# A change to a kernel

A Trainium2 kernel in raw Bass. Each change is traced through the code before it is run; then its result is given, and at the end why.

## The inputs

From the reference program:

~~~python
kernel_name = 'mk_hybrid_d1_jaxref_r8_6d8276'
~~~

The reference program's inputs, by name, type and shape:

~~~text
L0_attn_a_x: float32 [4, 1024, 256]
L0_attn_a_W_rvk: float32 [768, 256]
L0_attn_a_W_out: float32 [256, 256]
L0_attn_a_time_decay: float32 [256]
L0_attn_a_time_first: float32 [256]
L0_attn_b_wq: float32 [256, 256]
L0_attn_b_bq: float32 [256]
L0_attn_b_wk: float32 [256, 256]
L0_attn_b_bk: float32 [256]
L0_attn_b_wv: float32 [256, 256]
L0_attn_b_bv: float32 [256]
L0_attn_b_wg: float32 [256, 256]
L0_attn_b_bg: float32 [256]
L0_attn_b_wo: float32 [256, 256]
L0_attn_b_bo: float32 [256]
L0_attn_b_gn_w: float32 [256]
L0_attn_b_gn_b: float32 [256]
L0_attn_b_gamma: float32 [16]
L0_ffn_router_w: float32 [256, 64]
L0_ffn_router_bias: float32 [64]
L0_ffn_wg: float32 [64, 256, 64]
L0_ffn_wu: float32 [64, 256, 64]
L0_ffn_wd: float32 [64, 64, 256]
L0_ffn_swg: float32 [2, 256, 256]
L0_ffn_swu: float32 [2, 256, 256]
L0_ffn_swd: float32 [2, 256, 256]
~~~

## The kernel

This version passes the check below. Parts that the changes do not touch are left out, as marked.

~~~python
from contextlib import ExitStack
import concourse.bass as bass
from concourse import mybir
P = 128
F32 = mybir.dt.float32
BF16 = mybir.dt.bfloat16
I32 = mybir.dt.int32
U32 = mybir.dt.uint32
ALU = mybir.AluOpType
ACT = mybir.ActivationFunctionType
AX_X = mybir.AxisListType.X
EPS = 1e-5
# ... lines 13 to 42 left out
class Chain:
    def __init__(self, engine, sem, per_turn=0, turn=0, before=0):
        self.engine, self.sem, self.n = engine, sem, 0
        self.base = per_turn * turn + before
# ... lines 47 to 58 left out
def time_mix(nc, k, x, w_rvk, w_out, time_decay, time_first):
    B, T, C = x.shape
    TB = T // P
    CH = C // P
    N = 512
    BLK = N // P
    HALVES = B * T // N
    UNITS = HALVES * CH
    RING = 4
# ... lines 68 to 75 left out
    first = arena.take(CH)
# ... lines 77 to 102 left out
    with ExitStack() as ctx:
        sem = Sems(nc, ctx, "mix")
# ... lines 105 to 107 left out
        def sums(engine, steps, n):
            b, h, c = place(n)
            i, before = n % RING, slice(h * N, (h + 1) * N)
            engine.wait_ge(sem("pq_ready"), n + 1)
            engine.wait_ge(sem("exp1"), n + 1)
            engine.tensor_tensor(num[:, i, :], wa[:, i, :], p[:, b % 2, c, before], ALU.mult)
            steps.step(engine.tensor_tensor(wa[:, i, :], wa[:, i, :], q[:, b % 2, c, before], ALU.mult))
# ... lines 115 to 129 left out
        def _(act):
            act.dma_start(decay, time_decay.rearrange("(h p) -> p h", p=P), allow_slow_non_contiguous=True)\
                .then_inc(sem("tm"), 16)
            act.dma_start(first, time_first.rearrange("(h p) -> p h", p=P), allow_slow_non_contiguous=True)\
# ... lines 134 to 261 left out
        def _(dve):
# ... lines 263 to 270 left out
            def leads():
# ... lines 272 to 275 left out
                steps.link(dve.tensor_tensor(lead, first, decay, ALU.subtract))
# ... lines 277 to 289 left out
            def differences(n):
                _, h, c = place(n)
                before, after = slice(h * N, (h + 1) * N), slice(h * N + 1, (h + 1) * N + 1)
# ... lines 293 to 296 left out
                dve.scalar_tensor_tensor(delta[:, n % RING, :], pk[:, :], decay[:, c:c + 1], o[:, c, before],
# ... lines 298 to 316 left out
                for j in range(2):
                    dve.wait_ge(sem("op_full"), 2 * g + j + 1)
                    tiles = k.res[:, BLK * g + 2 * j:BLK * g + 2 * j + 2, :]
                    dve.tensor_tensor(tiles, tiles, banks[j][:, :].rearrange("p (j c) -> p j c", c=C), ALU.add)\
                        .then_inc(sem("op_read"), 1)
            statistics(0)
            leads()
            statistics(1)
            statistics(2)
            differences(0)
            for n in range(UNITS + 4):
                if n + 1 < UNITS:
                    differences(n + 1)
                if n % 2 == 1 and (n + 5) // 2 < HALVES:
                    statistics((n + 5) // 2)
                if n < UNITS:
                    states(n)
                if n % 2 == 1 and n >= 5:
                    add_output((n - 5) // 2)
                if 2 <= n < UNITS + 2:
                    outputs(n - 2)
                if n == UNITS - 1:
                    sums(dve, steps, n).then_inc(sem("last_sums"), 1)
            dve.wait_ge(sem("op_read"), 2 * HALVES)
class Slots:
    TAIL = 8
    NOWHERE = 32768
    def __init__(self, nc, tokens, width, experts, choices):
        self.tiles = tokens * choices // P + experts
        self.pairs = tokens * choices
        assert self.pairs <= self.NOWHERE
        self.x = [nc.dram_tensor(f"slots_x{turn}", (self.tiles * P, width + tail), F32, kind="Internal").ap()
                  for turn, tail in ((1, 0), (2, self.TAIL))]
        self.y = nc.dram_tensor("slots_y", (self.tiles * P, width), F32, kind="Internal").ap()
        self.y_of = nc.dram_tensor("pairs_y", (self.pairs, width), F32, kind="Internal").ap()
        self.expert = nc.dram_tensor("slots_expert", (self.tiles,), I32, kind="Internal").ap()
class Choices:
    def __init__(self, k, sem, ring, transfers, first=0):
        self.k, self.sem, self.ring, self.transfers, self.first = k, sem, ring, transfers, first
        self.G, self.K = ring.shape[1], ring.shape[2]
# ... lines 357 to 367 stand in the diff
            pool.indirect_dma_start(out=self.ring[:, t % self.G, i, :], in_=self.k.slots.y, out_offset=None,
                                    in_offset=bass.IndirectOffsetOnAxis(ap=self.k.slot[:, t, i:i + 1], axis=0))\
                .then_inc(self.sem(f"in{t % self.G}_{i % 2}"), 16)
    def load(self, sp, t):
        self.free(sp, t)
        rows = self.k.slots.y_of.rearrange("(t p i) d -> t p i d", p=P, i=self.K)
        sp.dma_start(self.ring[:, t % self.G], rows[t]).then_inc(self.sem(f"in{t % self.G}_0"), 16)
    def add_pair(self, dve, pair, turn, place):
        for i in range(self.K):
            self.add_part(dve, pair, turn, place, i)
    def add_part(self, dve, pair, turn, place, i):
        k = self.k
        for j in range(2):
            if i == 0:
                for parity in range(min(self.transfers, 2)):
                    transfers = self.transfers // 2 if self.transfers > 1 else 1
                    dve.wait_ge(self.sem(f"in{place + j}_{parity}"), 16 * transfers * turn + 16 * transfers)
            else:
                dve.wait_ge(self.sem("added"), 2 * self.K * (pair - self.first // 2) + 2 * i + j - 1)
            tile = one_tile(k.res, 2 * pair + j)
            weight = k.gate[:, bass.ds(2 * pair + j, 1), i:i + 1].rearrange("p o i -> p (o i)")
            dve.scalar_tensor_tensor(tile, self.ring[:, place + j, i, :], weight, tile, ALU.mult, ALU.add)\
                .then_inc(self.sem("added"), 1)
    def settled(self, dve, pairs):
        dve.wait_ge(self.sem("added"), 2 * self.K * (pairs - self.first // 2))
def experts(nc, k, phase, turn, scatters, early, sum_tiles, router_w, router_bias, w_gu, w_d, sw_gu, sw_d, out=None):
    NT, D = k.res.shape[1], k.res.shape[2]
    E = router_w.shape[1]
    F = w_d.shape[1]
    K = 4
    KH = D // P
    BLK = 4
    N = BLK * P
    NB = NT // BLK
    SH = sw_d.shape[0] // P
    NX = k.slots.tiles
    slots = k.slots
    x_slots = slots.x[scatters]
    FB = early
    FFN_LATER = range(FB, NB)
    W = x_slots.shape[1]
# ... lines 409 to 420 left out
    ends = arena.take(NB, E)
# ... lines 422 to 431 left out
    rstd = arena.take(NB, BLK)
    offset = arena.take(NB, BLK)
# ... lines 434 to 452 left out
    tile_expert_i = arena.take(2).bitcast(I32)
    sd = arena.take(SH, D)
    rw = arena.take(KH, E)
    bias = arena.take(BLK, E)
    stats = arena.take(BLK, 6)
    moments = arena.take(NB, BLK, 2)
    best = arena.take(BLK, 8)
    which = arena.take(BLK, 8).bitcast(U32)
    choices_of = arena.take(BLK, K)
    xnt += [arena.take(KH, N) for _ in range(TRING - 1)]
    sg = arena.take(2, N)
    sht = arena.take(HRING, N)
    assert arena.at <= k.ZERO_AT
    arena.at = at_experts
    XRING, XTRING, YRING, RING = (8, 2, 4, 8) if scatters else (5, 3, 4, 8)
    HTRING = 3 if scatters else 4
    xin = arena.take(XRING, 2, W)
    xt = arena.take(XTRING, 2 * KH * P)
    weights = arena.take(3, 2, KH, 2 * F)
    sig = arena.take(2, 2 * P)
    ht = arena.take(HTRING, 2 * P)
    wd_pair = arena.take(HTRING, D)
    ytile = arena.take(YRING, 2, D)
    if scatters:
        every_expert = arena.take(NX).bitcast(I32)
        hits = arena.take(4, K)
        target = arena.take(4)
        goes_to = every_expert
    elif out is None:
        assert arena.at <= k.ZERO_AT + 64
    G = 8
    if sum_tiles:
        arena.at = 0
        chosen_y = arena.take(G, K, D)
        late_sgu = arena.take(KH, 2 * SH * P)
        late_sd = arena.take(SH, D)
        late_xn = arena.take(max(len(FFN_LATER), 1), BLK, D)
        late_xnt = arena.take(2, KH * N).rearrange("p r (h n) -> p r h n", n=N)
        GRING, LATE_HRING = 3, 2 * SH
        late_sg = arena.take(GRING, N)
        late_sht = arena.take(LATE_HRING, N)
# ... lines 494 to 499 stand in the diff
        sem = Sems(nc, ctx, phase)
        wide = [ctx.enter_context(nc.psum_tensor(f"{phase}_wide{i}", [P, 2, N], F32)) for i in range(2)]
        narrow = [ctx.enter_context(nc.psum_tensor(f"{phase}_narrow{i}", [P, N], F32)) for i in range(4)]
        tp = narrow[0][:, :]
        down_ps = narrow[1][:, :].rearrange("p (j d) -> p j d", d=D)
        lg = narrow[2][:, 0:BLK * E].rearrange("p (j e) -> p j e", e=E)
        ranks = narrow[3][:, :].rearrange("p (j e) -> p j e", e=E)
        gate_ps = [wide[i][:, 0, :] for i in range(2)]
        up_ps = [wide[i][:, 1, :] for i in range(2)]
        def tp_of(n, h):
            return narrow[1][:, :] if n == 0 and h else tp
        handed = {"slots": sem("slots_handed"), "y": sem("y_handed")}
        def hand_over(engine, what):
            engine.sem_inc(handed[what], 1)
            engine.wait_ge(handed[what], 5)
        def route_sync(sp):
            sp.dma_start(rw, router_w.rearrange("(h p) n -> p h n", p=P)).then_inc(sem("rw"), 16)
            for j in range(BLK):
                sp.dma_start(bias[:, j, :], router_bias.rearrange("(o e) -> o e", o=1).to_broadcast([P, E]))\
                    .then_inc(sem("rw"), 16)
            sp.dma_start(sgu, sw_gu.rearrange("(h p) n -> p h n", p=P)).then_inc(sem("shared_w"), 16)
            sp.dma_start(sd, sw_d.rearrange("(j p) n -> p j n", p=P)).then_inc(sem("shared_w"), 16)
            sp.dma_start(wgu, w_gu.rearrange("(h p) e n -> p h e n", p=P)).then_inc(sem("wgu"), 16)
            def load_down(first, end):
                sp.dma_start(wd[0:F, first:end], w_d[first:end].rearrange("e f d -> f e d")).then_inc(k.wd_in, 16)
            assert XN_END % D == 0 and SGU_END % D == 0
            for n in range(NB):
                if n == NB - 2:
                    sp.wait_ge(sem("tile_expert"), 1)
                    sp.dma_start(slots.expert.rearrange("(p j) -> p j", j=2), tile_expert_i[0:NX // 2])\
                        .then_inc(sem("expert_out"), 16)
                    sp.wait_ge(sem("expert_out"), 16)
                    sp.dma_start(expert_row[0:1], slots.expert.rearrange("(o n) -> o n", o=1)).then_inc(sem("expert_in"), 16)
                if n == NB - 1:
                    sp.wait_ge(sem("gu_full"), SH * FB)
                    load_down(XN_END // D, SGU_END // D)
                    sp.wait_ge(sem("picks_done"), NB)
                    load_down(SGU_END // D, E)
                if n < NB - 1:
                    sp.wait_ge(sem(f"landed{n}"), LANDED)
                    load_down(BLK * n * W // D, BLK * (n + 1) * W // D)
            sp.wait_ge(sem("expert_in"), 16)
            sp.wait_ge(sem("wgu"), 16)
            hand_over(sp, "slots")
        def route_tensor(pe):
            def transposes(n, h):
                pe.wait_ge(sem("xn_done"), BLK * (n + 1))
                if n:
                    pe.wait_ge(sem("tp_read"), KH * n + h)
                for j in range(BLK):
                    last = pe.transpose(tp_of(n, h)[:, j * P:(j + 1) * P], xn[:, BLK * n + j, h * P:(h + 1) * P],
                                        k.ident[:, :])
                last.then_inc(sem("tp_full"), 1)
            def logits(n):
                pe.wait_ge(sem("tp_read"), KH * (n + 1))
                if n:
                    pe.wait_ge(sem("lg_copied"), n)
                for j in range(BLK):
                    for h in range(KH):
                        last = pe.matmul(lg[:, j, :], xnt[n % TRING][:, h, j * P:(j + 1) * P], rw[:, h, :],
                                         start=h == 0, stop=h == KH - 1)
                last.then_inc(sem("lg_full"), 1)
            def rank(n):
                pe.wait_ge(sem("chosen_ready"), n + 1)
                if n:
                    pe.wait_ge(sem("ranks_read"), n)
                pe.matmul(ranks[:, 0:BLK, :], k.tri_bf[:, :], chosen[:, :], start=True, stop=False, skip_group_check=True)
                for back in range(1, BLK):
                    pe.matmul(ranks[:, back:BLK, :], k.ones_bf[:, :], chosen[:, 0:(BLK - back) * E],
                              start=False, stop=back == BLK - 1, skip_group_check=True)
                for j in range(BLK):
                    last = pe.matmul(ranks[:, BLK, :], k.ones_bf[:, :], chosen[:, j * E:(j + 1) * E],
                                     start=j == 0, stop=j == BLK - 1, skip_group_check=True)
                last.then_inc(sem("ranked"), 1)
            def gate_up(n, j):
                q = SH * n + j
                pe.wait_ge(sem("tp_read"), KH * (n + 1))
                if q >= 2:
                    pe.wait_ge(sem("sht_ready"), q - 1)
                for bank, at in ((gate_ps[q % 2], j * P), (up_ps[q % 2], (SH + j) * P)):
                    for h in range(KH):
                        last = pe.matmul(bank[:, :], sgu[:, h, at:at + P], xnt[n % TRING][:, h, :],
                                         start=h == 0, stop=h == KH - 1)
# ... lines 583 to 610 left out
            for n in range(FB):
                a = n + AHEAD
                gate_up(n, 2)
                if a < NB:
                    transposes(a, 0)
                gate_up(n, 3)
                if a < NB:
# ... lines 618 to 620 left out
                if a < NB:
# ... lines 622 to 625 left out
                if a < NB:
                    rank(a)
                down(n, 1)
            pe.wait_ge(sem("tp_full"), KH * NB)
            pe.wait_ge(sem("lg_full"), NB)
            pe.wait_ge(sem("ranked"), NB)
# ... lines 632 to 634 left out
        def route_scalar(act):
# ... lines 636 to 674 left out
            for n in range(FB):
                a = n + AHEAD
                silu(n, 2)
                if a < NB:
                    keep_transposes(a, 0)
                silu(n, 3)
                if a < NB:
                    keep_transposes(a, 1)
                if n + 1 < FB:
                    silu(n + 1, 0)
                if a < NB:
                    keep_logits(a)
                if n + 1 < FB:
                    silu(n + 1, 1)
                if a + 1 < NB:
                    normalise(a + 1)
            act.preload_act_table(ACT.Exp)
            act.wait_ge(sem("gates_shifted"), 1)
            act.activation(gate, gate, ACT.Exp).then_inc(sem("gate_exps"), 1)
            act.wait_ge(sem("xn_done"), BLK * NB)
            act.wait_ge(sem("tp_read"), KH * NB)
            act.wait_ge(sem("lg_copied"), NB)
            act.wait_ge(sem("sg_ready"), SH * FB)
            act.wait_ge(sem("gate_exps"), 1)
            hand_over(act, "slots")
        def route_gpsimd(pool):
            pool.iota(tile_no[0:NX // 2], [[P, 2]], base=0, channel_multiplier=2 * P,
                      allow_small_or_imprecise_dtypes=True).then_inc(sem("tables"), 1)
            powers = Chain(pool, sem("power_steps"))
            def power(first, end):
                pool.wait_ge(sem("var_ready"), end)
                powers.link(pool.tensor_tensor(rstd[:, first:end], rstd[:, first:end],
                                               k.minus_half[:, 0:BLK * (end - first)].rearrange("p (n j) -> p n j", j=BLK),
                                               ALU.pow))
                pool.tensor_tensor(offset[:, first:end], offset[:, first:end], rstd[:, first:end], ALU.mult)\
                    .then_inc(sem("moments_ready"), end - first)
            if scatters:
                pool.iota(xn[:, :, D + K:D + 2 * K], [[K * P, NT], [1, K]], base=-slots.NOWHERE, channel_multiplier=K,
                          allow_small_or_imprecise_dtypes=True).then_inc(sem("tables"), 1)
            power(0, 1)
            power(1, 2)
            power(2, 5)
            pool.wait_ge(k.slots_zeroed, 16 * k.ZEROINGS * (1 + scatters))
            pool.wait_ge(sem("tables"), 2 if scatters else 1)
            for n in range(NB):
                pool.wait_ge(sem("xn_done"), BLK * (n + 1))
                pool.wait_ge(sem("slots_ready"), n + 1)
# ... lines 722 to 727 stand in the diff
                if n == 1:
                    power(5, 8)
            pool.wait_ge(sem("moments_ready"), NB)
            hand_over(pool, "slots")
        def route_vector(dve):
            steps = Chain(dve, sem("steps"))
            def statistics(n):
                for j in range(BLK):
                    steps.step(dve.bn_stats(stats[:, j, :], k.res[:, BLK * n + j, :]))
                steps.settled()
                for j in range(BLK):
                    steps.step(dve.bn_aggr(moments[:, n, j], stats[:, j, :]))
                steps.settled()
                steps.step(dve.tensor_scalar(rstd[:, n], moments[:, n, :, 1], EPS, None, ALU.add))
                steps.link(dve.tensor_scalar(offset[:, n], moments[:, n, :, 0], -1.0, None, ALU.mult))
                dve.sem_inc(sem("var_ready"), 1)
            def normalise_first(first):
                dve.wait_ge(sem("moments_ready"), 1)
                for j in range(first, BLK):
                    dve.tensor_scalar(xn[:, j, 0:D], k.res[:, j, :], rstd[:, 0, j:j + 1], offset[:, 0, j:j + 1],
                                      ALU.mult, ALU.add).then_inc(sem("xn_done"), 1)
            def choose(n):
                hots = hot[n % LRING]
                by_choice = hots.rearrange("p (t i) e -> p t i e", i=K)
                sums = chosen.rearrange("p (t e) -> p t e", e=E)
                dve.wait_ge(sem("lg_full"), n + 1)
                steps.link(dve.tensor_tensor(biased, lg[:, :, :], bias, ALU.add))
                dve.sem_inc(sem("lg_biased"), 1)
                for j in range(BLK):
                    steps.step(dve.max(best[:, j, :], biased[:, j, :]))
                steps.settled()
                for j in range(BLK):
                    steps.step(dve.max_index(which[:, j, :], best[:, j, :], biased[:, j, :]))
                steps.settled()
                choice = xn[:, BLK * n:BLK * (n + 1), D:D + K] if scatters else choices_of
                steps.link(dve.tensor_copy(choice, which[:, :, 0:K]))
                steps.link(dve.tensor_tensor(by_choice,
                                             k.iota64[:, 0:E].unsqueeze(1).unsqueeze(1).to_broadcast([P, BLK, K, E]),
                                             choice.unsqueeze(3).to_broadcast([P, BLK, K, E]), ALU.is_equal))
                steps.link(dve.tensor_tensor(sums, by_choice[:, :, 0, :], by_choice[:, :, 1, :], ALU.add))
                for i in range(2, K):
                    steps.link(dve.tensor_tensor(sums, sums, by_choice[:, :, i, :], ALU.add))
                dve.sem_inc(sem("chosen_ready"), 1)
# ... lines 771 to 832 left out
            def name_pages():
                HALF = NX // 2
                passed = picked.rearrange("p t e -> p (t e)")[0:HALF, 0:NB * E]
# ... lines 836 to 861 left out
            for n in range(FB):
# ... lines 863 to 866 left out
                if a <= NB:
# ... lines 868 to 871 left out
                if a < NB:
# ... lines 873 to 876 left out
                if a < NB:
                    slots_of(a)
                if a == NB - 1:
                    name_pages()
            add_down(FB - 1, 1)
            steps.link(dve.tensor_reduce(gate_max, gate, AX_X, ALU.max))
            steps.link(dve.tensor_tensor(gate, gate, gate_max.unsqueeze(2).to_broadcast([P, NT, K]), ALU.subtract))
            dve.sem_inc(sem("gates_shifted"), 1)
            dve.wait_ge(sem("gate_exps"), 1)
            steps.link(dve.tensor_reduce(gate_sum, gate, AX_X, ALU.add))
            steps.link(dve.reciprocal(gate_sum, gate_sum))
            steps.link(dve.tensor_tensor(gate, gate, gate_sum.unsqueeze(2).to_broadcast([P, NT, K]), ALU.mult))
            dve.wait_ge(sem("sht_ready"), SH * FB)
            dve.wait_ge(sem("down_read"), 2 * FB)
            hand_over(dve, "slots")
        def exp_sem(name):
            return sem("exp_" + name)
        xt_ps, h_ps, y_ps = narrow[0:2], narrow[2:4], wide
        x_v = x_slots.rearrange("(s p t) d -> s p t d", p=P, t=2)
        y_v = slots.y.rearrange("(s p t) d -> s p t d", p=P, t=2)
        NP = NX // 2
        HIDDEN, DOWN = 2, 4
        Y_LANDED = 32 if scatters else 16
        assert NP % RING == 0
        def load_experts(engine, held, first):
            row = expert_row[0:1, 2 * first:2 * (first + RING)]
            _, values = nc.values_load_multi_w_load_instructions(
                row, engines=[engine], min_val=0, max_val=E - 1,
                skip_runtime_bounds_check_because="tile_expert is an index below 64 by its mask")
            for at in range(RING):
                held[first + at] = values[2 * at:2 * at + 2]
        def copy_weights(engine, expert, n, j):
            return engine.tensor_copy(weights[:, n % 3, j], wgu[:, :, bass.ds(expert, 1), :].rearrange("p h o n -> p h (o n)"))
        def down_of(expert):
            return wd[0:F, bass.ds(expert, 1), :].rearrange("p o n -> p (o n)")
        def experts_sync(sp):
            def load(n):
                if n >= XRING:
                    sp.wait_ge(exp_sem("xt_full"), n - XRING + 1)
                    if scatters:
                        sp.wait_ge(exp_sem("targets"), (n - XRING) // 2 + 1)
                sp.dma_start(xin[:, n % XRING], x_v[n]).then_inc(exp_sem(f"x_in{n % XRING}"), 16)
            def store(n):
                sp.wait_ge(exp_sem("y_kept"), n + 1)
                sp.dma_start(y_v[n], ytile[:, n % YRING]).then_inc(exp_sem(f"y_out{n % YRING}"), 16)
            sp.wait_ge(sem(f"landed{NB - 1}"), LANDED)
            load(0)
            load(1)
            if scatters:
                sp.dma_start(every_expert, slots.expert.rearrange("(o n) -> o n", o=1).to_broadcast([P, NX]))\
                    .then_inc(exp_sem("every_expert"), 16)
            for n in range(2, XRING):
                load(n)
            first, end = BLK * (NB - 1) * W // D, BLK * NB * W // D
            sp.dma_start(wd[0:F, first:end], w_d[first:end].rearrange("e f d -> f e d")).then_inc(k.wd_in, 16)
            if scatters:
                for n in range(XRING, NP):
                    load(n)
            else:
                for s in range(NP + DOWN):
                    if s + XRING < NP:
                        load(s + XRING)
                    if s >= DOWN:
                        store(s - DOWN)
            hand_over(sp, "y")
        def experts_tensor(pe):
            def transposes(n):
                pe.wait_ge(exp_sem(f"x_in{n % XRING}"), 16 * (n // XRING + 1))
                if n >= 2:
                    pe.wait_ge(exp_sem("xt_read"), n - 1)
                for j in range(2):
                    for h in range(KH):
                        last = pe.transpose(xt_ps[n % 2][:, (j * KH + h) * P:(j * KH + h + 1) * P],
                                            xin[:, n % XRING, j, h * P:(h + 1) * P], k.ident[:, :])
                last.then_inc(exp_sem("xt_full"), 1)
            def hidden(n):
                pe.wait_ge(exp_sem("weights_ready"), 2 * (n + 1))
                pe.wait_ge(exp_sem("xt_read"), n + 1)
                if n >= 2:
                    pe.wait_ge(exp_sem("ht_ready"), n - 1)
                for j in range(2):
                    for h in range(KH):
                        last = pe.matmul(h_ps[n % 2][:, j * P:(j + 1) * P], weights[:, n % 3, j, h, :],
                                         xt[:, n % XTRING, (j * KH + h) * P:(j * KH + h + 1) * P],
                                         start=h == 0, stop=h == KH - 1)
                last.then_inc(exp_sem("h_full"), 1)
            def down(n):
                pe.wait_ge(exp_sem("ht_ready"), n + 1)
                for j in range(2):
# ... lines 966 to 986 left out
            pe.wait_ge(exp_sem("y_full"), NP)
            hand_over(pe, "y")
        def experts_scalar(act):
            act.preload_act_table(ACT.Silu)
            held = {}
            load_experts(mybir.EngineType.Activation, held, 0)
            def keep_xt(n):
                act.wait_ge(exp_sem("xt_full"), n + 1)
                if n >= XTRING:
                    act.wait_ge(exp_sem("h_full"), n - XTRING + 1)
                act.activation(xt[:, n % XTRING], xt_ps[n % 2][:, :], ACT.Copy).then_inc(exp_sem("xt_read"), 1)
            def silu(n):
                act.wait_ge(exp_sem("h_full"), n + 1)
                if n >= 2:
                    act.wait_ge(exp_sem("ht_ready"), n - 1)
                act.activation(sig[F:2 * F, n % 2], h_ps[n % 2][0:F, 0:2 * P], ACT.Silu).then_inc(exp_sem("sig_ready"), 1)
            def stage_down(n):
                if n == 0:
                    act.wait_ge(k.wd_in, 16 * WD_LOADS * turn)
                if n and n % RING == 0:
                    load_experts(mybir.EngineType.Activation, held, n)
                if n >= HTRING:
                    act.wait_ge(exp_sem("y_full"), n - HTRING + 1)
                for j in range(0 if scatters else 1, 2):
                    act.activation(wd_pair[j * F:(j + 1) * F, n % HTRING, :], down_of(held[n][j]), ACT.Copy)\
                        .then_inc(exp_sem(f"wd_ready{j}"), 1)
            for s in range(NP + HIDDEN):
                if s < NP:
                    keep_xt(s)
                if s >= HIDDEN:
                    silu(s - HIDDEN)
                    stage_down(s - HIDDEN)
            act.wait_ge(exp_sem("xt_read"), NP)
            act.wait_ge(exp_sem("sig_ready"), NP)
            act.wait_ge(exp_sem("wd_ready1"), NP)
            if scatters:
                act.wait_ge(exp_sem("wd_ready0"), NP)
            hand_over(act, "y")
        def experts_gpsimd(pool):
            if scatters:
                for n in range(NP):
# ... lines 1028 to 1033 stand in the diff
                            oob_is_err=False, out_offset=bass.IndirectOffsetOnAxis(
                                ap=goes_to[:, 2 * n + j:2 * n + j + 1], axis=0))\
                            .then_inc(exp_sem(f"y_out{n % YRING}"), 16)
                hand_over(pool, "y")
                return
            held = {}
            def gate_up(n):
                if n % RING == 0:
                    load_experts(mybir.EngineType.Pool, held, n)
                if n >= 3:
                    pool.wait_ge(exp_sem("h_full"), n - 2)
                for j in range(2):
                    copy_weights(pool, held[n][j], n, j).then_inc(exp_sem("weights_ready"), 1)
            def stage_down(n):
                if n == 0:
                    pool.wait_ge(k.wd_in, 16 * WD_LOADS * turn)
                if n >= HTRING:
                    pool.wait_ge(exp_sem("y_full"), n - HTRING + 1)
                pool.tensor_copy(wd_pair[0:F, n % HTRING, :], down_of(held[n][0])).then_inc(exp_sem("wd_ready0"), 1)
            for s in range(NP + HIDDEN):
                if s < NP:
                    gate_up(s)
                if s >= HIDDEN:
                    stage_down(s - HIDDEN)
            pool.wait_ge(exp_sem("weights_ready"), 2 * NP)
            pool.wait_ge(exp_sem("wd_ready0"), NP)
            hand_over(pool, "y")
        def experts_vector(dve):
            held = {}
            steps = Chain(dve, exp_sem("target_steps"))
            def gate_up(n):
                if n % RING == 0:
                    load_experts(mybir.EngineType.DVE, held, n)
                if n >= 3:
                    dve.wait_ge(exp_sem("h_full"), n - 2)
                for j in range(2):
                    copy_weights(dve, held[n][j], n, j).then_inc(exp_sem("weights_ready"), 1)
            def find_targets(n):
                for i in range(2):
                    dve.wait_ge(exp_sem(f"x_in{(n + i) % XRING}"), 16 * ((n + i) // XRING + 1))
                tails = xin[:, n % XRING:n % XRING + 2, :, D:].rearrange("p s t d -> p (s t) d")
# ... lines 1075 to 1089 left out
            def keep_y(n):
                dve.wait_ge(exp_sem("y_full"), n + 1)
                if n >= YRING:
                    dve.wait_ge(exp_sem(f"y_out{n % YRING}"), Y_LANDED * (n // YRING))
                dve.tensor_copy(ytile[:, n % YRING], y_ps[n % 2][:, :, 0:D]).then_inc(exp_sem("y_kept"), 1)
# ... lines 1095 to 1118 left out
        choices = Choices(k, sum_sem, chosen_y, 1 if scatters else K)
# ... lines 1120 to 1122 left out
        def sum_sync(sp):
# ... lines 1124 to 1126 left out
            if scatters:
                for place in range(YRING):
                    sp.wait_ge(exp_sem(f"y_out{place}"), Y_LANDED * NP // YRING)
                for t in range(sum_tiles):
                    choices.load(sp, t)
            if out is not None:
                view = out.rearrange("b (t p) c -> p (b t) c", p=P)
                for n in range(NB):
# ... lines 1135 to 1137 left out
                sp.wait_ge(sum_sem("stored"), 16 * NB)
# ... lines 1139 to 1189 left out
            def normalise(m):
                n = FB + m
                for j in range(BLK):
                    last = act.activation(late_xn[:, m, j, :], k.res[:, BLK * n + j, :], ACT.Identity,
                                          bias=offset[:, n, j:j + 1], scale=rstd[:, n, j:j + 1])
                last.then_inc(sum_sem("xn_done"), 1)
            def keep_transposes(m, h):
                act.wait_ge(sum_sem("tp_full"), KH * m + h + 1)
                if m >= 2:
                    act.wait_ge(sum_sem("gu_full"), SH * (m - 1))
                act.activation(late_xnt[:, m % 2, h, :], tp[:, :], ACT.Copy).then_inc(sum_sem("tp_read"), 1)
            def silu(q):
                act.wait_ge(sum_sem("gu_full"), q + 1)
                if q >= GRING:
                    act.wait_ge(sum_sem("sht_ready"), q - GRING + 1)
                act.activation(late_sg[:, q % GRING, :], late_gate_ps[q % GRING][:, :], ACT.Silu).then_inc(sum_sem("sg_ready"), 1)
            normalise(0)
            for m in range(1, LATE):
                if m <= 2:
                    keep_transposes(m - 1, 0)
                    keep_transposes(m - 1, 1)
                normalise(m)
            if LATE <= 2:
                keep_transposes(LATE - 1, 0)
                keep_transposes(LATE - 1, 1)
            for q in range(SH):
                silu(q)
            for m in range(LATE):
                if m + 1 < LATE:
                    silu(SH * (m + 1))
                    silu(SH * (m + 1) + 1)
                if m + 2 < LATE:
                    keep_transposes(m + 2, 0)
                if m + 1 < LATE:
                    silu(SH * (m + 1) + 2)
                    silu(SH * (m + 1) + 3)
                if m + 2 < LATE:
                    keep_transposes(m + 2, 1)
        def sum_gpsimd(pool):
            if not scatters:
# ... lines 1230 to 1236 stand in the diff
                if q >= LATE_HRING:
                    dve.wait_ge(sum_sem("down_full"), 2 * ((q - LATE_HRING) // SH + 1))
                dve.tensor_tensor(late_sht[:, q % LATE_HRING, :], late_sg[:, q % GRING, :], late_up_ps[q % GRING][:, :], ALU.mult)\
                    .then_inc(sum_sem("sht_ready"), 1)
            def add_choices(pair):
                if pair >= PAIRS * FB:
                    dve.wait_ge(sum_sem("down_read"), pair - PAIRS * FB + 1)
                choices.add_pair(dve, pair, 2 * pair // G, 2 * pair % G)
            def add_down(m, half):
                dve.wait_ge(sum_sem("down_full"), 2 * m + half + 1)
                at = BLK * (FB + m) + 2 * half
                tiles = k.res[:, at:at + 2, :]
                dve.tensor_tensor(tiles, tiles, down_ps[:, :, :], ALU.add).then_inc(sum_sem("down_read"), 1)
            assert FB == 6 and PAIRS == 2
            if scatters:
                for pair in range(SUMMED):
                    add_choices(pair)
                    if 1 <= pair <= SH * LATE:
                        multiply(pair - 1)
                    if pair == 6:
                        add_down(0, 0)
                    if 9 <= pair <= 11:
                        add_down((pair - 8) // 2, (pair - 8) % 2)
            else:
                assert SUMMED == 4
                add_choices(0)
                multiply(0)
                multiply(1)
                add_choices(1)
                for q in range(2, 6):
                    multiply(q)
                add_choices(2)
                add_down(0, 0)
                multiply(6)
                multiply(7)
                add_choices(3)
                add_down(0, 1)
                for half in range(2):
                    add_down(1, half)
        block = ctx.enter_context(nc.Block())
# ... lines 1277 to 1301 left out
def retention(nc, k, w_qk, w_vg, w_o, b_q, b_k, b_vg, b_o, gn_w, gn_b, gamma, batches, zeroes):
    B = batches
    NT, D = k.res.shape[1], k.res.shape[2]
    TB = NT // B
# ... lines 1306 to 1310 left out
    BLK = 4
    N = BLK * P
# ... lines 1313 to 1349 left out
    W = 3 * P + 1
# ... lines 1351 to 1365 left out
    with ExitStack() as ctx:
        sem = Sems(nc, ctx, "ret")
        choices = Choices(k, sem, chosen_y, k.gate.shape[2], first=TB)
# ... lines 1369 to 1381 left out
        def tp_project(b, h, first):
            return h if first else H + TP_TURN * (b - 1) + TB + h
# ... lines 1384 to 1395 left out
        def _(sp):
# ... lines 1397 to 1427 left out
            for pair in range(TB // 2, PAIRS) if zeroes else ():
                sp.wait_ge(sem("added"), 2 * choices.K * (pair + 1 - TB // 2))
# ... lines 1430 to 1432 left out
        def _(pe):
            def transpose_x(b, h, first=False):
                pe.wait_ge(sem("tp_read"), tp_project(b, h, first) + 1)
# ... lines 1436 to 1527 left out
            for h in range(H):
                transpose_x(0, h, first=True)
# ... lines 1530 to 1557 left out
        def _(act):
# ... lines 1559 to 1567 left out
            def copy_xt(b, h, first=False):
                act.wait_ge(sem("tp_full"), tp_project(b, h, first) + 1)
# ... lines 1570 to 1572 left out
                act.wait_ge(sem("tp_read"), tp_project(b, h, first) + 2)
# ... lines 1574 to 1612 left out
            for h in range(H):
                normalise(0, h)
                copy_xt(0, h, first=True)
# ... lines 1616 to 1645 left out
        def _(pool):
            thirds = values.rearrange("p t g (s d) -> p (t g) s d", d=DH)
            pool.memset(thirds[:, :, 1, :], 0.0).then_inc(sem("values_cleared"), 1)
            pool.memset(blocks, 1.0).then_inc(sem("blocks"), 1)
            pool.memset(reverse, 0.0).then_inc(sem("reverse"), 1)
            pool.wait_ge(sem("reverse"), 1)
            pool.affine_select(out=reverse, in_=reverse, compare_op=ALU.not_equal, fill=1.0, base=1 - P,
                               pattern=[[1, P]], channel_multiplier=1).then_inc(sem("reverse"), 1)
            pool.wait_ge(sem("blocks"), 1)
            cells = blocks.rearrange("p (a b) -> p a b", b=DH)
            pool.affine_select(out=cells, in_=cells, compare_op=ALU.is_ge, fill=0.0, base=0,
                               pattern=[[-DH, HC], [0, DH]], channel_multiplier=1).then_inc(sem("blocks"), 1)
            pool.wait_ge(sem("blocks"), 2)
            pool.affine_select(out=cells, in_=cells, compare_op=ALU.is_ge, fill=0.0, base=DH - 1,
                               pattern=[[DH, HC], [0, DH]], channel_multiplier=-1).then_inc(sem("blocks"), 1)
            powers_made = Chain(pool, sem("power_steps"))
            def layernorm_power(n):
                pool.wait_ge(sem("var_ready"), n + 1)
                powers_made.link(pool.tensor_tensor(rstd, rstd, k.minus_half[:, 0:BLK], ALU.pow))
                pool.tensor_tensor(offset, offset, rstd, ALU.mult).then_inc(sem("rstd_ready"), 1)
            def decay_k(b, h):
                pool.wait_ge(sem("pjt_read"), pjt_project(b, h) + 2 * CH)
                for c in range(CH):
                    k4 = kt[:, c, h * N:(h + 1) * N].rearrange("p (j n) -> p j n", n=P)
                    s4 = kst[:, c, h * N:(h + 1) * N].rearrange("p (j n) -> p j n", n=P)
                    pool.tensor_tensor(s4, k4, k_decay[:, c, :].unsqueeze(1).to_broadcast([P, BLK, P]), ALU.mult)\
                        .then_inc(sem("kst_ready"), 1)
            def decay_q(b, h):
                pool.wait_ge(sem("pjt_read"), pjt_project(b, h) + CH)
                for c in range(CH):
                    q4 = qst[:, c, h * N:(h + 1) * N].rearrange("p (j n) -> p j n", n=P)
                    pool.tensor_tensor(q4, q4, q_decay[:, c, :].unsqueeze(1).to_broadcast([P, BLK, P]), ALU.mult)\
                        .then_inc(sem("qst_ready"), 1)
            def add_output_bias(b):
                pool.wait_ge(sem("choices_added"), b + 1)
                tiles = k.res[:, bass.ds(TB * b, TB), :]
                pool.tensor_tensor(tiles, tiles, bias_o.unsqueeze(1).to_broadcast([P, TB, D]), ALU.add)\
                    .then_inc(sem("bias_added"), 1)
            def group_power(b):
                pool.wait_ge(sem("group_var"), b + 1)
                pool.tensor_tensor(group_scale, group_scale, k.minus_half[:, 0:CH], ALU.pow)\
                    .then_inc(sem("group_rstd"), 1)
            layernorm_power(0)
# ... lines 1689 to 1695 stand in the diff
            decay_q(0, 0)
            gather(1, [2, 3])
            decay_k(0, 1)
            decay_q(0, 1)
            pool.wait_ge(sem("blocks"), 3)
            pool.wait_ge(sem("w_o"), 16 * LOADS)
            add_output_bias(0)
            layernorm_power(H)
            gather(1, [4, 5, 6])
            for b in range(B - 1):
                more = b + 2 < B
                gather(b + 1, [7])
                if more:
                    gather(b + 2, range(5))
                layernorm_power(H * (b + 1) + 1)
                decay_k(b + 1, 0)
                add_output_bias(b + 1)
                if more:
                    gather(b + 2, [5])
                    layernorm_power(H * (b + 2))
                group_power(b)
                if more:
                    gather(b + 2, [6])
                pool.wait_ge(sem("gated"), CH * (b + 1))
                decay_q(b + 1, 0)
                decay_k(b + 1, 1)
                decay_q(b + 1, 1)
            group_power(B - 1)
        @block.vector
        def _(dve):
            dve.sem_inc(sem("tp_read"), 1)
            dve.sem_inc(sem("rt_read"), 1)
            dve.sem_inc(sem("up_read"), 1)
            dve.sem_inc(sem("pjv_read"), 2)
            def statistics(b, h, first=False):
                if not first:
                    choices.settled(dve, TB // 2 * b + BLK // 2 * (h + 1))
                if not first or h:
                    dve.wait_ge(sem("xn_ready"), TB * b + BLK * h)
                steps = Chain(dve, sem("ln_steps"), (2 * BLK + 2) * H, b, (2 * BLK + 2) * h)
# ... lines 1736 to 1746 left out
            def add_choices(b, pair):
                choices.add_pair(dve, TB // 2 * b + pair, TB // G * (b - 1) + 2 * pair // G, 2 * pair % G)
# ... lines 1749 to 1825 left out
            statistics(0, 0, first=True)
# ... lines 1827 to 1846 left out
            statistics(0, 1, first=True)
# ... lines 1848 to 1941 left out
def kernel(**inputs):
# ... lines 1943 to 1947 left out
    D = g[a + "x"].shape[-1]
# ... lines 1949 to 1980 left out
~~~

## The check

Each version is built for the chip and then run in the instruction-level simulator with its race detector on. The run must end, and the outputs must be finite and agree with the reference within bounds. A version can fail by a data race, a semaphore race, a deadlock, NaN or inf, wrong values, a read of memory that it has not written, or a refusal by the build. The simulator fills memory that was never written with NaN and refuses most reads of bytes that still belong to an earlier tile. The race detector takes semaphore waits and drains, with what follows from them, as order. Queue order serves between TensorE's matmuls and transposes, except in the row-tile case below; on another engine it does not order a compute instruction's write after an earlier compute instruction's read, whatever the distance. It also counts as data races, when nothing orders them, two engines on one PSUM bank and 32-partition quadrant, reads included; two matmuls from different row tiles of one tiling mode into one bank and quadrant; and two Pool instructions in which different Q7 cores both read or both write the same 16 partitions, the cores being counted from each operand's start partition. A wait on an engine's compute instruction covers its earlier compute instructions. Most reads of SBUF or PSUM bytes last written under another tensor's name are refused, padding included.

## Change 1, to the kernel above

~~~diff
--- before.py
+++ after.py
@@ -357,11 +357,11 @@
     def free(self, engine, t):
         if t - self.first >= self.G:
             engine.wait_ge(self.sem("added"), 2 * self.K * ((t - self.first - self.G) // 2 + 1))
-    def gather(self, pool, t, apart=False):
+    def gather(self, pool, t, under_way):
         self.free(pool, t)
         for i in range(self.K):
-            before = self.K * (t - self.first) + i - 2
-            if apart and before >= 0:
+            before = self.K * (t - self.first) + i - under_way
+            if before >= 0:
                 turn, place = divmod(before // self.K, self.G)
                 pool.wait_ge(self.sem(f"in{(self.first + place) % self.G}_{i % 2}"),
                              16 * (self.K // 2 * turn + before % self.K // 2 + 1))
@@ -494,6 +494,7 @@
         assert arena.at <= E * D + 2 * KH * E * F
     AHEAD = 3
     LANDED = 16 * BLK * K
+    UNDER_WAY = 2
     WD_LOADS = NB + 2
     assert 1 <= FB < NB - AHEAD + 2
     with ExitStack() as ctx:
@@ -722,6 +723,9 @@
                 for j in range(BLK):
                     t = BLK * n + j
                     for i in range(K):
+                        before = K * t + i - UNDER_WAY
+                        if before >= 0:
+                            pool.wait_ge(sem(f"landed{before // (BLK * K)}"), 16 * (before % (BLK * K) + 1))
                         pool.indirect_dma_start(out=x_slots, in_=xn[:, t, :], in_offset=None,
                                                 out_offset=bass.IndirectOffsetOnAxis(ap=slot[:, t, i:i + 1], axis=0))\
                             .then_inc(sem(f"landed{n}"), 16)
@@ -1028,6 +1032,8 @@
                     if n % 2 == 0:
                         pool.wait_ge(exp_sem("targets"), n // 2 + 1)
                     pool.wait_ge(exp_sem("y_kept"), n + 1)
+                    if n >= 2:
+                        pool.wait_ge(exp_sem(f"y_out{(n - 2) % YRING}"), Y_LANDED * ((n - 2) // YRING + 1))
                     for j in range(2):
                         pool.indirect_dma_start(
                             out=slots.y_of, in_=ytile[:, n % YRING, j, :], in_offset=None, bounds_check=slots.pairs - 1,
@@ -1230,7 +1236,7 @@
                 for place in range(YRING):
                     pool.wait_ge(exp_sem(f"y_out{place}"), Y_LANDED * NP // YRING)
                 for t in range(sum_tiles):
-                    choices.gather(pool, t)
+                    choices.gather(pool, t, UNDER_WAY)
         def sum_vector(dve):
             def multiply(q):
                 dve.wait_ge(sum_sem("sg_ready"), q + 1)
@@ -1689,7 +1695,7 @@
             layernorm_power(1)
             def gather(b, tiles):
                 for t in tiles:
-                    choices.gather(pool, TB * b + t, apart=True)
+                    choices.gather(pool, TB * b + t, 2)
             gather(1, [0, 1])
             pool.wait_ge(sem("decay"), 16 * 4 * CH)
             decay_k(0, 0)
~~~

### Trace

1. The diff, hunk by hunk.
 - `Choices.gather`: `apart=False` becomes a required `under_way`. The wait on `in{place}_{i % 2}` is now for the transfer `under_way` earlier, and is always applied once such a transfer exists.
 - `experts`: a constant `UNDER_WAY = 2`.
 - `route_gpsimd`: before each indirect scatter into `x_slots`, a new wait on `landed{before // (BLK * K)}` for `16 * (before % (BLK * K) + 1)`.
 - `experts_gpsimd`, scatter branch: from n = 2, a new wait on `y_out{(n - 2) % YRING}`.
 - `sum_gpsimd`: `choices.gather(pool, t, UNDER_WAY)`.
 - `retention`: `choices.gather(pool, TB * b + t, 2)` in place of `apart=True`.
 No buffer, shape or PSUM bank changes.

2. Names and operands. `UNDER_WAY` is bound in the body of `experts` before its nested functions run, and `route_gpsimd` and `sum_gpsimd` close over it. Both printed calls of `gather` pass the third argument. The added instructions are waits only, so no operand rule is touched and no new bytes are read. No semaphore name is new: `landed{n}`, `y_out{i}` and `in{i}_{p}` all exist already.

3. `gather` with `under_way` = 2 and K = 4. Take `first` = 0, as in the sum phase.
 - t = 0: i = 0 and 1 give `before` = -2 and -1, so no wait. i = 2 gives 0: `in0_0` >= 16*(0+0+1) = 16. i = 3 gives 1: `in0_1` >= 16.
 - t = 1, i = 0: `before` = 2, `in0_0` >= 16*(2//2+1) = 32.
 - t - `first` = 8, i = 0, which only retention reaches: `before` = 30, `divmod(7, 8)` = (0, 7), `in7_0` >= 32, which is that slot's second even transfer.
 Can two increments be in flight on one of these semaphores? Parity separates i from i - 1. The second even transfer of a tile is issued only after the first even one has met its wait. At each wait exactly one unfinished transfer can raise that semaphore, so the value names one transfer. The next lap on a slot comes 8 tiles later, after waits covering all earlier transfers. The even distance also makes `i % 2` the parity of `before`. This closes.

4. `gather` against deadlock. `free` waits on `added`, raised by Vector. Vector's `add_part` waits for `16 * transfers * turn + 16 * transfers` with `transfers` = 2, so 32 per parity and lap. Gathers of the current lap are issued without needing later Vector work, and each new wait is on a transfer already issued. No cycle is formed. In retention the formula equals the former `apart=True` path (`i - 2`), so nothing alters there.

5. `experts_gpsimd`. The wait is `exp_sem(f"y_out{(n - 2) % YRING}")` >= `Y_LANDED * ((n - 2) // YRING + 1)`, with YRING = 4 and Y_LANDED = 32.
 - n = 2: `y_out0` >= 32, both halves (j = 0, 1) of pair 0.
 - n = 3: `y_out1` >= 32.
 - n = 6: `y_out0` >= 64, both halves of pair 4.
 The two halves share a semaphore, but the value is their full sum, and the next pair on it (n + 2) has not been issued. No mixture reaches the value early. Vector's `keep_y(n)` waits for `y_out{n % YRING}` of pair n - 4, which the pool issued well before. There is no cycle and no ambiguity here.

6. The routing scatter. The printed lines are
 `before = K * t + i - UNDER_WAY`
 `pool.wait_ge(sem(f"landed{before // (BLK * K)}"), 16 * (before % (BLK * K) + 1))`
 followed by `pool.indirect_dma_start(...).then_inc(sem(f"landed{n}"), 16)`.
 BLK * K = 16, so all 16 scatters of block n raise the one semaphore `landed{n}`; unlike `in{..}_{i % 2}`, it has no parity.
 By hand, n = 0:
 - scatter 0 (t = 0, i = 0): `before` = -2, no wait, issued.
 - scatter 1: `before` = -1, no wait, issued.
 - scatter 2: `before` = 0, wait `landed0` >= 16.
 At that wait scatters 0 and 1 are both in flight and both add 16 to `landed0`.

7. Question: does 16 on `landed0` mean that scatter 0 has landed? Scatter 1 alone supplies 16. Under the Trainium skill's DMA page, each participating SDMA engine posts +1 independently, so eight from one scatter and eight from the other also reach 16. That page says two DMAs through the same engine are not ordered in completion, and warns that when two in flight share a semaphore a wait for the earlier can pass on the later one's increments. Both scatters sit on the Pool queue, but issue order there supplies no completion order. Nothing printed lies between scatters 0 and 1 to make the first finish before the second is issued.

8. Middle and last trips.
 - Scatter 9: `before` = 7, `landed0` >= 128, while scatters 7 and 8 can be outstanding: 112 plus any 16 of 32.
 - Scatter 16 (n = 1, t = 4, i = 0): `before` = 14, `landed0` >= 240, while scatter 15 also raises `landed0`. Ambiguous again.
 - Scatter 17: `before` = 15, `landed0` >= 256, the full total, exact.
 - Scatter 18: `before` = 16, `landed1` >= 16, while 16 and 17 are in flight on `landed1`.
 With NB = 8 (`power(5, 8)` and FB = 6), the pattern recurs in every block: 15 of 16 targets per block are below the full count with a second increment pending.

9. Does it become a data fault first? The scatters' data use is guarded by `sp.wait_ge(sem(f"landed{n}"), LANDED)` with LANDED = 256, the sum of all sixteen, which is exact. Reads of `x_slots` therefore still follow all scatters, and reuse of a block of `xn` by `load_down` still follows that block's scatters. The new waits only throttle, so values and data order stay intact. The ambiguity itself is what the check names: a wait that different increments can meet.

10. Deadlock in the scatter loop. Each wait is for a scatter already issued, and the semaphore does reach the value. `power(5, 8)` after n = 1 is only delayed by the throttle. No hang appears.

11. Weighing. The gathers and the expert scatters are sound: their semaphores carry one outstanding group per wait. The routing scatter holds two transfers in flight on a single `landed{n}` and waits for a partial count that either can meet. It arises at the third scatter of the first routing phase, on any schedule, ahead of the other changed places. The forecast is a semaphore race on `landed0`, with output values otherwise unaffected.

Verdict before the run: it fails with a semaphore race (chance of passing: 8 in 100).

### Result

The version failed with a semaphore race.

~~~text
SemaphoreRace: Pool (I-6466) waits for semaphore $109 moe1_landed0 >= 16, which can be met by Pool (I-6460) (incremented it to 16) and also by Pool (I-6463) (incremented it to 32): on hardware the wait may pass after either.
~~~

## Trying a fix

Steps 6 and 7 found this fault: scatter 2 waits for moe1_landed0 >= 16 (I-6466) while scatters 0 and 1 (I-6460, I-6463) may each meet it. Waiting only before even scatters, for all earlier ones, makes every count exact without further semaphores.

~~~diff
--- before.py
+++ after.py
@@ -724,6 +724,6 @@
                     t = BLK * n + j
                     for i in range(K):
-                        before = K * t + i - UNDER_WAY
-                        if before >= 0:
+                        before = K * t + i - 1
+                        if before >= 0 and i % UNDER_WAY == 0:
                             pool.wait_ge(sem(f"landed{before // (BLK * K)}"), 16 * (before % (BLK * K) + 1))
                         pool.indirect_dma_start(out=x_slots, in_=xn[:, t, :], in_offset=None,
~~~

Scatter 2 now waits for landed0 >= 32, scatter 16 for landed0 >= 256 and scatter 18 for landed1 >= 32. Each value counts every increment issued so far, and later ones follow the wait. At most two scatters stay under way, and the LANDED waits are unchanged. No semaphore is added and each awaited scatter is already issued. What remains is a second fault in the gathers or expert scatters, which steps 3 and 5 found sound. Chance of passing: 92 in 100.

The patched version passed the check.

The run confirms that pairwise waiting removes the race on `landed0`; the patched version was not run on a chip. It cures the fault but adds more order than the two-under-way limit needs: each even scatter also waits for the odd one just before it, so the overlap between pairs is given up. The waits in the gathers and the expert scatters passed with it.

## Why change 1 failed

For a wait for at least a count, an uncounted increment is safe when ordered after the wait or after the counted increments; scatter 1's is ordered after neither. The Trainium skill's DMA page gives the ground: increments of DMAs in flight mix. Before the change the printed waits on `landed{n}` were for the full 256 only.

On a chip the failing wait could pass early, letting a third scatter out; data use stayed behind the full 256. Whether that does damage is not settled; not run.

The trace in hindsight. The forecast was right, and step 7 decided it. One count in step 8 is false: 15 ambiguous targets of 16 hold for blocks 0 to 6, but in the last block `before` stops at 125, so the pool waits on `landed7` for 14 targets only, 16 to 224, all of them ambiguous. The counts 128 at scatter 9, 240 at scatter 16 and 256 at scatter 17 hold. Steps 3 and 5, which cleared the gathers and the expert scatters, are borne out as far as the checker goes, since the patched version keeps those waits unchanged. Step 9's claim that values stay intact on a chip is not run.

To carry over. When a change throttles DMAs by waiting for an earlier one while a later one is already issued, check whether the later one raises the semaphore waited on. If the wait does not count that increment, it must be ordered after the wait or after the increments that are counted; otherwise the count cannot tell which transfer landed. A partial count that includes every increment issued so far, like the 32 in the patch, is exact when later ones follow the wait.
